# A change to a kernel

A Trainium2 kernel in raw Bass. Each change is traced through the code before it is run; then its result is given, and at the end why.

## The inputs

From the reference program:

~~~python
kernel_name = 'mk_adj_preln_d4_adj_r2_318d94'
~~~

The reference program's inputs, by name, type and shape:

~~~text
x: float32 [2048, 128]
adj: float32 [2048, 2048]
L1_gnn_W: float32 [128, 256]
L1_gnn_b: float32 [128]
L2_gnn_conv_w: float32 [7, 128, 128]
L2_gnn_conv_b: float32 [7, 128]
L2_gnn_pool_w: float32 [3, 128]
L2_gnn_bn_g: float32 [7, 128]
L2_gnn_bn_b: float32 [7, 128]
L3_gnn_weight: float32 [256, 128]
~~~

## The kernel

This version passes the check below. Parts that the changes do not touch are left out, as marked.

~~~python
import concourse.bass as bass
from concourse import mybir
from contextlib import ExitStack
F32 = mybir.dt.float32
F16 = mybir.dt.float16
BF16 = mybir.dt.bfloat16
I32 = mybir.dt.int32
U32 = mybir.dt.uint32
ALU = mybir.AluOpType
ACT = mybir.ActivationFunctionType
AX = mybir.AxisListType
P = 128
N0 = 2048
NL = [N0 >> l for l in range(4)]
TL = [n // P for n in NL]
QL = [max(1, n // 512) for n in NL]
CW = [min(512, n) for n in NL]
S = 2048.0
SY = 16.0
LN_EPS = 1e-5
BN_EPS = 1e-5
CLAMP = 9.0109139
GL = [0, 1, 2, 3, 2, 1, 0]
SPLIT = (1, 3)
RANKS_BEFORE = {3: 2, 4: 1, 5: 0}
class Banks:
    def __init__(self, full, free):
        self.full, self.free = full, free
        self.count = [0] * 8
        self.at = {}
        self.turn = {"aux": 0}
    def plan(self, stage, n, banks=None, first=0):
        for i in range(first, first + n):
            b = banks[i % len(banks)] if banks else 4 + self.turn["aux"] % 4
            if not banks:
                self.turn["aux"] += 1
            self.at[(stage, i)] = (b, self.count[b])
            self.count[b] += 1
    def bank(self, stage, i=0):
        return self.at[(stage, i)][0]
    def wait_free(self, pe, stage, i=0):
        b, nth = self.at[(stage, i)]
        if nth:
            pe.wait_ge(self.free[b], nth)
    def filled(self, ins, stage, i=0):
        ins.then_inc(self.full[self.at[(stage, i)][0]], 1)
    def wait_full(self, eng, stage, i=0):
        b, nth = self.at[(stage, i)]
        eng.wait_ge(self.full[b], nth + 1)
    def read(self, ins, stage, i=0):
        ins.then_inc(self.free[self.at[(stage, i)][0]], 1)
    def wait_read(self, eng, stage, i=0):
        b, nth = self.at[(stage, i)]
        eng.wait_ge(self.free[b], nth + 1)
class Steps:
    def __init__(self, eng, sem):
        self.eng, self.sem, self.n = eng, sem, 0
    def did(self, ins):
        ins.then_inc(self.sem, 1)
        self.n += 1
    def settle(self):
        self.eng.wait_ge(self.sem, self.n)
def graph_stack_kernel(nc, x, adj, sage_w, sage_b, conv_w, conv_b, pool_w, bn_g, bn_b, cat_w, out):
    ctx = ExitStack()
    with ctx:
        def sb(name, shape, dt=F32):
            return ctx.enter_context(nc.sbuf_tensor(name, shape, dt))
        sems = {}
        def sem(name):
            if name not in sems:
                sems[name] = ctx.enter_context(nc.semaphore(name))
            return sems[name]
        atp_dram = [nc.dram_tensor(f"adjT_part{j}", [N0, N0], F16).ap() for j in range(2)]
        a_dram = {l: nc.dram_tensor(f"a{l}_rows", [NL[l], NL[l]], F32).ap() for l in (1, 2)}
        at_dram = {l: nc.dram_tensor(f"a{l}T_rows", [NL[l], NL[l]], F32).ap() for l in (1, 2)}
        pay_dram = [nc.dram_tensor(f"features{l}", [NL[l], P], F32).ap() for l in range(3)]
        ps = ctx.enter_context(nc.psum_tensor("ps", [P, 8, 512], F32))
# ... lines 78 to 151 left out
        def lsel(l):
            return view(big, 64, [TL[l], NL[l + 1]]), view(big, 80, [TL[l], NL[l + 1]])
# ... lines 154 to 184 left out
        permf = sb("permf", [P, 8])
        full = [sem(f"bank{b}_full") for b in range(8)]
        free = [sem(f"bank{b}_free") for b in range(8)]
        bk = Banks(full, free)
        def between(g, n):
            return {1: {0: [("dnrow", 0)], 2: [("dnrow", 1)],
                        **{3 + i: [("nat", i // 2, i % 2)] for i in range(12)}},
                    2: {0: [("dnrow", 0), ("nat", 0, 0)], **{rt: [("nat", rt, 0)] for rt in range(1, 4)}},
                    3: {0: [("dnrow", 0), ("rankrow", 0)]},
                    4: {0: [("rankrow", 0)], 1: [("rankrow", 1)]},
                    5: {2 * q: [("rankrow", q)] for q in range(4)}}[g].get(n, [])
        def nat_in_pooling(l, t):
            return [(6 + t // 2, t % 2)] if l == 1 and t < 4 else []
        accs = [0, 1, 2, 3]
        bk.plan("setup", 1)
        bk.plan("pnorm", 1)
        bk.plan("msg", 4, accs)
        bk.plan("adjT", 64)
        bk.plan("csum0", 1)
        bk.plan("msg_nat", 1)
        bk.plan("csum1", 1)
        bk.plan("msg_nat", 3, first=1)
        bk.plan("prod1", 4, accs)
        for q, stage in enumerate(["dnrow0", "dnrow0", "hT1", "hT1", "dnrow0", "dnrow0", "hT1", "hT1"]):
            bk.plan(stage, 1, first=(0, 1, 0, 1, 2, 3, 2, 3)[q])
        bk.plan("out1", 4)
        def plan_gcn(g):
            q = QL[GL[g]]
            for c in range(q):
                if g == 0:
                    bk.plan("hT2", 1, [bk.bank("out1", 0)], first=c)
                    bk.plan("y0", 1, [bk.bank("out1", 1 + c % 2)], first=c)
                else:
                    bk.plan(f"y{g}", 1, first=c)
            if g in (1, 2, 3):
                bk.plan(f"rowsum{g}", 1)
            bk.plan(f"conv{g}", q, accs)
            if g == 6:
                bk.plan("dnrow0b", 4)
            elif g:
                for n in range(q * TL[GL[g]]):
                    for kind, *i in between(g, n):
                        if kind == "nat":
                            bk.plan(f"nat{GL[g]}_{i[0]}_{i[1]}", 1)
                        else:
                            bk.plan(f"dnrow{g}" if kind == "dnrow" else f"rankrow{RANKS_BEFORE[g]}", 1, first=i[0])
        def plan_pool(l):
            bk.plan(f"score{l}", QL[l], accs)
# ... lines 233 to 288 left out
 "cmp_used": [(l, TL[l] - 1) for l in levels],
# ... lines 290 to 303 left out
        def at(name, stage, n):
            before = 0
            for s, total in signals[name]:
                if s == stage:
                    return sem(name), before + n
                before += total
            raise KeyError((name, stage))
        def aux(stage, i=0):
            return ps[:, bk.bank(stage, i), :]
        def xin_of(g):
            return {0: hT, 1: feat1, 2: feat2, 3: feat3, 4: xin, 5: xin, 6: hT}[g]
        def z_of(g):
            return zT0 if GL[g] == 0 else zTs
        def bn_out(g):
            return {0: res[0], 1: res[1], 2: res[2], 3: zTs, 4: zTs, 5: zTs, 6: zT0}[g]
        def scratch(l):
            if l == 0:
                return srow0, cmp0, pay0, xs0
            return srow_s, cmp_s, pay_s, xs_s
        def blk(t):
            return slice((t % 4) * P, (t % 4 + 1) * P)
        def chunk_tiles(l, q):
            return range(4 * q, min(4 * q + 4, TL[l]))
        def normed(eng, s, c):
            if s:
                eng.wait_ge(*at("ln_h", s, 2 * c + 2))
            eng.wait_ge(*at("ln_h_act", s, 2 * c + 2 if s else 4 * c + 4))
        def ring_row_in(eng, it):
            eng.wait_ge(sem(f"row_in{it % 4}"), 16 * (it // 4 + 1))
        def sel_read(eng, l, c):
            if l == 1:
                bk.wait_read(eng, f"sel0_{c}_0")
                bk.wait_read(eng, f"sel0_{c}_1")
            else:
                bk.wait_read(eng, f"sel{l - 1}_{c}")
        def cmps(l, t):
            return 2 * (t + 1) - (1 if t == TL[l] - 1 else 0)
# ... lines 341 to 370 left out
            def pay_out(l):
                for q in range(QL[l]):
                    bk.wait_read(sp, f"pay{l}", q)
                sp.dma_start(pay_dram[l].rearrange("(t p) d -> p t d", p=P), scratch(l)[2][:, 0:TL[l], :])\
                    .then_inc(sem("pay_out"), 16)
# ... lines 376 to 385 left out
            def at_lo_in(jt):
                sp.dma_start(at_lo[:, jt:jt + 4, :],
                             atp_dram[1][jt * P:(jt + 4) * P, :].rearrange("(t p) k -> p t k", p=P))\
                    .then_inc(sem("at_lo_back"), 16)
# ... lines 390 to 448 left out
            def gather(dst, src, index, done):
                nc.gpsimd.indirect_dma_start(
                    out=dst, out_offset=None, in_=src,
                    in_offset=bass.IndirectOffsetOnAxis(index, 0)).then_inc(done, 16)
            def gather_features(l):
                pool.wait_ge(*at("pay_out", l, 16))
                for t in range(TL[l + 1]):
                    gather(scratch(l)[3][:, t, :], pay_dram[l], perm[l][:, t:t + 1].bitcast(U32), sem("xs_in"))
            def unit_diag(l, c):
                sel_read(pool, l, c)
                b = aT[l][:, c, c * P:(c + 1) * P]
                nc.gpsimd.affine_select(out=b, in_=b, compare_op=ALU.not_equal, fill=1.0,
                                        base=0, pattern=[[-1, P]], channel_multiplier=1)\
                    .then_inc(sem("unit"), 1)
# ... lines 463 to 467 left out
            def p0(c):
                return perm[0][:, c:c + 1].bitcast(U32)
            def gather_l0(rt):
                if rt >= 3:
                    bk.wait_full(pool, f"selL0_{rt - 3}", 3)
                gather(g_ring[rt % 3], adj, p0(rt), sem(f"g_in{rt % 3}"))
            def gather_b0(c):
                if c >= 2:
                    bk.wait_full(pool, f"selB0_{c - 2}", 3)
                for j in range(2):
                    gather(b_ring[c % 2][j], atp_dram[j], p0(c), sem(f"b_in{c % 2}"))
# ... lines 479 to 511 left out
        def _(act):
            def copy_out(stage, i, dst, src, **kw):
                bk.wait_full(act, stage, i)
                bk.read(nc.scalar.activation(dst, src, ACT.Copy, **kw), stage, i)
            def layernorm(s, behind=lambda c: None):
                def std(c):
                    cs = slice(4 * c, 4 * c + 4)
                    act.wait_ge(*at("ln_mv", s, 4 * c + 4))
                    nc.scalar.activation(lnp[:, 0, cs], mv[:, cs, 1], ACT.Sqrt,
                                         bias=eps[:, 2:3] if s in SPLIT else eps[:, 0:1],
                                         scale=1.0 / (S * S) if s in SPLIT else 1.0).then_inc(sem("ln_std"), 1)
                def rest(c):
                    act.wait_ge(*at("ln_r", s, c + 1))
                    for t in range(4 * c + (2 if s else 0), 4 * c + 4):
                        nc.scalar.activation(h_nat[:, t, :], x_nat[:, t, :], ACT.Relu,
                                             bias=lnp[:, 2, t:t + 1], scale=lnp[:, 1, t:t + 1])\
                            .then_inc(sem("ln_h_act"), 1)
                    if s in SPLIT:
                        normed(act, s, c)
                        nc.scalar.activation(xh[:, 4 * c:4 * c + 4, :], h_nat[:, 4 * c:4 * c + 4, :],
                                             ACT.Relu).then_inc(sem("x_hi"), 1)
                for c in range(4):
                    std(c)
                    rest(c)
                    behind(c)
# ... lines 537 to 556 left out
            for q in range(4):
                copy_out("msg", q, zT0[:, q * 512:(q + 1) * 512], ps[:, q, :])
            def hT_out(stage, scale, chunks=range(4)):
                for q in chunks:
                    bk.wait_full(act, stage, q)
                    bk.read(nc.scalar.activation(hT[:, q * 512:(q + 1) * 512], aux(stage, q), ACT.Relu, scale=scale),
                            stage, q)
            def product_out(stage):
                for q in range(4):
                    copy_out(stage, q, zT0[:, q * 512:(q + 1) * 512], ps[:, q, :], scale=1.0 / (S * S))
            def degree_root(l):
                act.wait_ge(*at("deg", l, 2))
                nc.scalar.activation(degs[:, 1, 0:TL[l]], degs[:, 0, 0:TL[l]], ACT.Sqrt)\
                    .then_inc(sem("deg_root"), 1)
            def dn_row_out(l, stage, chunks=None):
                for q in chunks or range(QL[l]):
                    copy_out(stage, q, dn_row[l][:, q * CW[l]:(q + 1) * CW[l]], aux(stage, q)[:, 0:CW[l]],
                             scale=1.0 / (S * SY) if l == 0 else 1.0)
            def natural(l, rt, q):
                if rt >= 2 and q == 0 and l == 1:
                    act.wait_ge(*at(f"a_out_{rt % 2}", l, 16 * (rt // 2)))
                copy_out(f"nat{l}_{rt}_{q}", 0, nst[l][rt][:, q * CW[l]:(q + 1) * CW[l]],
                         aux(f"nat{l}_{rt}_{q}")[:, 0:CW[l]])
            def conv(g):
                l, w = GL[g], CW[GL[g]]
                if g in (1, 2, 3):
                    degree_root(l)
                act.wait_ge(*at("dn", l, 1))
                if l == 0:
                    act.wait_ge(sem("dny"), 1)
                for q in range(QL[l]) if g else []:
                    bk.wait_full(act, f"y{g}", q)
                    ts = chunk_tiles(l, q)
                    for t in ts:
                        src = aux(f"y{g}", q)[:, blk(t)]
                        if l == 0:
                            nc.scalar.activation(xh[:, t, :], src, ACT.Copy, scale=dny[:, t:t + 1])\
                                .then_inc(sem("y_hi"), 1)
                        else:
                            ins = nc.scalar.activation(ys[:, t, :], src, ACT.Copy, scale=dn[l][:, t:t + 1])
                            if t == ts[-1]:
                                bk.read(ins, f"y{g}", q)
                if g == 6:
                    dn_row_out(0, "dnrow0b")
                for n in range(QL[l] * TL[l]) if l else []:
                    for kind, *i in between(g, n):
                        if kind == "nat":
                            natural(l, *i)
                        elif kind == "dnrow":
                            dn_row_out(l, f"dnrow{l}", i)
                        else:
                            up, q = RANKS_BEFORE[g], i[0]
                            copy_out(f"rankrow{up}", q, rank_row[up][:, q * CW[up]:(q + 1) * CW[up]],
                                     aux(f"rankrow{up}", q)[:, 0:CW[up]])
                act.wait_ge(*at("bn_mv", g, 1))
                nc.scalar.activation(bnp[:, 2:3], bnp[:, 1:2], ACT.Sqrt, bias=eps[:, 1:2])\
                    .then_inc(sem("bn_std"), 1)
                act.wait_ge(*at("bn_par", g, 1))
                for q in range(QL[l]):
                    sl = slice(q * w, (q + 1) * w)
                    nc.scalar.activation(bn_out(g)[:, sl], z_of(g)[:, sl], ACT.Identity,
                                         bias=bnp[:, 5:6], scale=bnp[:, 4:5]).then_inc(sem("bn"), 1)
            def pooling(l):
                cmp = scratch(l)[1]
                for t in range(TL[l]):
                    if t < TL[l] - 1:
                        b = (t + 1) * P
                        act.wait_ge(*at("cmp", l, cmps(l, t)))
                        if t:
                            act.wait_ge(*at("passed", l, t))
                        nc.scalar.activation(passed_junk[l][:, 0:NL[l] - b], cmp[t % 4][:, b:NL[l]], ACT.Copy,
                                             accum_out=passed[:, t:t + 1]).then_inc(sem("passed"), 1)
                    for rt, q in nat_in_pooling(l, t):
                        natural(l, rt, q)
                bk.wait_read(act, f"scol{l}")
                nc.scalar.activation(vals[:, 0:TL[l]], scol[:, 0:TL[l]], ACT.Tanh).then_inc(sem("vals"), 1)
                act.wait_ge(*at("vals", l, 1))
                pay = scratch(l)[2]
                for q in range(QL[l]):
                    bk.wait_full(act, f"pay{l}", q)
                    ts = chunk_tiles(l, q)
                    for t in ts:
                        ins = nc.scalar.activation(pay[:, t, 0:P], aux(f"pay{l}", q)[:, blk(t)],
                                                   ACT.Copy, scale=vals[:, t:t + 1])
                        if t == ts[-1]:
                            bk.read(ins, f"pay{l}", q)
            def kept_features(l):
                dst = {0: feat1, 1: feat2, 2: feat3}[l]
                for q in range(QL[l + 1]):
                    w = CW[l + 1]
                    copy_out(f"xs{l}", q, dst[:, q * w:(q + 1) * w], aux(f"xs{l}", q)[:, 0:w])
            layernorm(1)
            degree_root(0)
            dn_row_out(0, "dnrow0", [0, 1])
            hT_out("hT1", 1.0 / S, [0, 1])
            dn_row_out(0, "dnrow0", [2, 3])
            hT_out("hT1", 1.0 / S, [2, 3])
            product_out("prod1")
            def first_y(c):
                hT_out("hT2", 1.0, [c])
                bk.wait_full(act, "y0", c)
                nc.scalar.activation(xh[:, 4 * c:4 * c + 4, :], aux("y0", c).rearrange("p (a b) -> p a b", a=4),
                                     ACT.Copy).then_inc(sem("y_hi"), 1)
            layernorm(2, first_y)
            conv(0)
            pooling(0)
            def sel_l0(rt):
                for q in range(4):
                    bk.wait_full(act, f"selL0_{rt}", q)
                    nc.scalar.activation(sel_l[0][:, 4 * q:4 * q + 4, rt * P:(rt + 1) * P],
                                         aux(f"selL0_{rt}", q).rearrange("p (a b) -> p a b", a=4), ACT.Copy, scale=S)\
                        .then_inc(sem("sel_hi"), 1)
# ... lines 669 to 676 left out
            def sel0_out(c):
                if c == 0:
                    act.wait_ge(*at("pay_out", 0, 16))
                for half in range(2):
                    copy_out(f"sel0_{c}_{half}", 0, aT[1][:, c, half * 512:(half + 1) * 512],
                             ps[:, bk.bank(f"sel0_{c}_{half}"), :], scale=1.0 / (S * S))
            for rt in range(4):
                sel_l0(rt)
# ... lines 685 to 714 left out
            for g, l in ((3, 2), (4, 1), (5, 0)):
                up_natural(l)
                conv(g + 1)
            layernorm(3)
            hT_out("hT3", 1.0 / S)
            product_out("prod3")
        @block.vector
        def _(dve):
            own = Steps(dve, sem("dve_own"))
            V = nc.vector
# ... lines 725 to 727 left out
            def layernorm(s, ready, behind=lambda c: None):
                def moments(c):
                    ready(c)
                    for t in range(4 * c, 4 * c + 4):
                        own.did(V.bn_stats(stats[:, t, :], x_nat[:, t, :]))
                    own.settle()
                    for t in range(4 * c, 4 * c + 4):
                        V.bn_aggr(mv[:, t, :], stats[:, t, :]).then_inc(sem("ln_mv"), 1)
                def rest(c):
                    cs = slice(4 * c, 4 * c + 4)
                    dve.wait_ge(*at("ln_std", s, c + 1))
                    own.did(V.reciprocal(lnp[:, 1, cs], lnp[:, 0, cs]))
                    own.settle()
                    if s == 2:
                        own.did(V.tensor_tensor(lnp[:, 1, cs], lnp[:, 1, cs], dny[:, cs], ALU.mult))
                        own.settle()
                    V.scalar_tensor_tensor(lnp[:, 2, cs], mv[:, cs, 0], -1.0, lnp[:, 1, cs], ALU.mult, ALU.mult)\
                        .then_inc(sem("ln_r"), 1)
                    if s:
                        dve.wait_ge(*at("ln_r", s, c + 1))
                        for t in (4 * c, 4 * c + 1):
                            V.tensor_scalar(h_nat[:, t, :], x_nat[:, t, :], lnp[:, 1, t:t + 1],
                                            lnp[:, 2, t:t + 1], ALU.mult, ALU.add).then_inc(sem("ln_h"), 1)
                def low(c):
                    cs = slice(4 * c, 4 * c + 4)
                    dve.wait_ge(*at("x_hi", s, c + 1))
                    V.scalar_tensor_tensor(xl[:, cs, :].rearrange("p a b -> p (a b)"),
                                           h_nat[:, cs, :].rearrange("p a b -> p (a b)"), 0.0,
                                           xh[:, cs, :].rearrange("p a b -> p (a b)"), ALU.max, ALU.subtract)\
                        .then_inc(sem("x_lo"), 1)
                for c in range(4):
                    moments(c)
                    if c and s in SPLIT:
                        low(c - 1)
                    rest(c)
                    if c:
                        behind(c - 1)
                if s in SPLIT:
                    low(3)
                behind(3)
            bk.wait_read(dve, "setup")
            own.did(V.tensor_scalar(neg_g[:, :], cols[:, 7:14], -1.0, None, ALU.mult))
            V.tensor_tensor(degs[:, 0, 0:3], cols[:, 21:24], cols[:, 21:24], ALU.mult).then_inc(sem("pool_sq"), 1)
            bk.wait_read(dve, "pnorm")
            own.did(V.reciprocal(rnorm[:, 0:3], rnorm[:, 3:6]))
            layernorm(0, lambda c: dve.wait_ge(sem("x_in"), 16))
            for it in range(16):
                for q in range(4):
                    u = 4 * it + q
                    dve.wait_ge(sem("at_hi"), u + 1)
                    dst = [a[:, 4 * q:4 * q + 4, it * P:(it + 1) * P] for a in atp]
                    bk.read(V.scalar_tensor_tensor(dst[1], aux("adjT", u).rearrange("p (a b) -> p a b", a=4), S,
                                                   dst[0], ALU.mult, ALU.subtract), "adjT", u)
                if it % 2 and it < 15:
                    V.reduce_sum(rows[:, it:it + 1], ring[it % 4], axis=AX.X).then_inc(sem("rows_dve"), 1)
            def inverse_sums(part, ts):
                stage = f"csum{part}"
                bk.wait_full(dve, stage)
                bk.read(V.tensor_copy(csum[:, 0, ts], aux(stage)[:, ts]), stage)
                bk.wait_read(dve, stage)
                own.did(V.tensor_scalar(csum[:, 1, ts], csum[:, 0, ts], 0.0, None, ALU.is_equal))
                own.settle()
                own.did(V.tensor_tensor(csum[:, 0, ts], csum[:, 0, ts], csum[:, 1, ts], ALU.add))
# ... lines 791 to 807 left out
            def degrees(l):
# ... lines 809 to 818 left out
                own.settle()
                V.tensor_scalar(degs[:, 2, 0:n], degs[:, 0, 0:n], 0.0, None, ALU.is_gt).then_inc(sem("deg"), 1)
                dve.wait_ge(*at("deg", l, 1))
                V.tensor_scalar(degs[:, 0, 0:n], degs[:, 0, 0:n], 1e-30, None, ALU.max).then_inc(sem("deg"), 1)
                dve.wait_ge(*at("deg_root", l, 1))
                own.did(V.reciprocal(degs[:, 1, 0:n], degs[:, 1, 0:n]))
# ... lines 825 to 827 left out
                if l == 0:
                    V.tensor_scalar(dny[:, :], dn[0][:, :], SY, None, ALU.mult).then_inc(sem("dny"), 1)
            def dn_blocks(l, stage):
                for q in range(QL[l]):
# ... lines 832 to 839 left out
            def add_sage(q):
                bk.wait_full(dve, "out1", q)
                xc = x_nat[:, 4 * q:4 * q + 4, :].rearrange("p a b -> p (a b)")
                bk.read(V.tensor_tensor(biased, aux("out1", q).rearrange("p (a b) -> p a b", a=4),
                                        sageb.unsqueeze(1).to_broadcast([P, 4, P]), ALU.add), "out1", q)
                bk.wait_read(dve, "out1", q)
                V.scalar_tensor_tensor(xc, biased.rearrange("p a b -> p (a b)"), 0.0, xc, ALU.max, ALU.add)\
                    .then_inc(sem("x_out1"), 1)
                dve.wait_ge(sem("x_out1"), q + 1)
            dve.wait_ge(sem("dny"), 1)
            def first_y_low(c):
                dve.wait_ge(*at("y_hi", 0, c + 1))
                bk.read(V.tensor_tensor(xl[:, 4 * c:4 * c + 4, :], aux("y0", c).rearrange("p (a b) -> p a b", a=4),
                                        xh[:, 4 * c:4 * c + 4, :], ALU.subtract), "y0", c)
            layernorm(2, add_sage, first_y_low)
            def conv(g, stage_dn):
                l, w = GL[g], CW[GL[g]]
                if g == 6:
                    for q in range(4):
                        dve.wait_ge(*at("y_hi", g, 4 * q + 4))
                        dve.wait_ge(sem("dny"), 1)
                        for t in chunk_tiles(0, q):
                            ins = V.scalar_tensor_tensor(xl[:, t, :], aux(f"y{g}", q)[:, blk(t)], dny[:, t:t + 1],
                                                         xh[:, t, :], ALU.mult, ALU.subtract)
                        bk.read(ins, f"y{g}", q)
                if g == 6:
                    dn_blocks(0, "dnrow0b")
                if g in RANKS_BEFORE:
                    up = RANKS_BEFORE[g]
                    for q in range(QL[up]):
                        if q:
                            bk.wait_full(dve, f"rankrow{up}", q - 1)
                        for t in chunk_tiles(up, q):
                            V.tensor_scalar(rank_diag[:, t % 4, :], ident16[:, :], rank[up][:, t:t + 1], None,
                                            ALU.mult).then_inc(sem("rank_diag"), 1)
                def scaled(q):
                    bk.wait_read(dve, stage_dn, q)
                    bk.wait_full(dve, f"conv{g}", q)
                    sl = slice(q * w, (q + 1) * w)
                    z = z_of(g)[:, sl]
                    bk.read(V.tensor_tensor(z, ps[:, q, 0:w], dn_row[l][:, sl], ALU.mult), f"conv{g}", q)
                    bk.wait_read(dve, f"conv{g}", q)
                    if g == 6:
                        V.tensor_scalar(z, z, cols[:, g:g + 1], None, ALU.add).then_inc(sem("z"), 1)
                    else:
                        V.tensor_scalar(z, z, cols[:, g:g + 1], 0.0, ALU.add, ALU.max).then_inc(sem("z"), 1)
                    dve.wait_ge(*at("z", g, q + 1))
                    own.did(V.bn_stats(bnst[:, q, :], z))
                for q in range(QL[l]):
                    scaled(q)
                own.settle()
                V.bn_aggr(bnp[:, 0:2], bnst[:, 0:QL[l], :]).then_inc(sem("bn_mv"), 1)
                dve.wait_ge(*at("bn_std", g, 1))
                own.did(V.reciprocal(bnp[:, 3:4], bnp[:, 2:3]))
                own.settle()
                own.did(V.tensor_tensor(bnp[:, 6:7], bnp[:, 3:4], neg_g[:, g:g + 1], ALU.mult))
                own.did(V.tensor_tensor(bnp[:, 4:5], bnp[:, 3:4], cols[:, 7 + g:8 + g], ALU.mult))
                own.settle()
                V.scalar_tensor_tensor(bnp[:, 5:6], bnp[:, 0:1], bnp[:, 6:7], cols[:, 14 + g:15 + g],
                                       ALU.mult, ALU.add).then_inc(sem("bn_par"), 1)
            def pooling(l):
                n, w = NL[l], CW[l]
                srow, cmp = scratch(l)[0:2]
                V.tensor_scalar(pool_b, ones[:, :], cols[:, 21 + l:22 + l], rnorm[:, l:l + 1], ALU.mult, ALU.mult)\
                    .then_inc(sem("pool_b"), 1)
                for q in range(QL[l]):
                    bk.wait_full(dve, f"score{l}", q)
                    bk.read(V.tensor_scalar(srow[:, q * w:(q + 1) * w], ps[:, q, 0:w], CLAMP, -CLAMP,
                                            ALU.min, ALU.max), f"score{l}", q)
                for q in range(QL[l]):
                    bk.wait_read(dve, f"score{l}", q)
                bk.wait_full(dve, f"scol{l}")
                bk.read(V.tensor_copy(scol[:, 0:TL[l]], aux(f"scol{l}")[:, 0:TL[l]]), f"scol{l}")
                bk.wait_read(dve, f"scol{l}")
                dve.wait_ge(sem("index_col"), 3)
                for t in range(TL[l]):
                    m, tie, a, b = cmp[t % 4], ties[t % 2], t * P, (t + 1) * P
                    if t >= 2:
                        dve.wait_ge(*at("cmp", l, cmps(l, t - 2)))
                    if t >= 4:
                        dve.wait_ge(*at("cmp_used", l, t - 3))
                        dve.wait_ge(*at("passed", l, t - 3))
                    own.did(V.scalar_tensor_tensor(tie, srow[:, a:b], scol[:, t:t + 1], below,
                                                   ALU.is_equal, ALU.mult))
                    if b < n:
                        V.tensor_scalar(m[:, b:n], srow[:, b:n], scol[:, t:t + 1], None, ALU.is_le)\
                            .then_inc(sem("cmp"), 1)
                    own.settle()
                    V.scalar_tensor_tensor(m[:, a:b], srow[:, a:b], scol[:, t:t + 1], tie, ALU.is_lt, ALU.add)\
                        .then_inc(sem("cmp"), 1)
                last = TL[l] - 1
                dve.wait_ge(*at("passed", l, last))
                own.did(V.tensor_tensor(passed[:, 0:last], later[:, 16 - TL[l]:15], passed[:, 0:last], ALU.subtract))
                own.did(V.memset(passed[:, last:last + 1], 0.0))
                own.settle()
                bk.wait_full(dve, f"rank{l}")
                bk.read(V.tensor_tensor(rank[l][:, :], aux(f"rank{l}")[:, 0:TL[l]], passed[:, 0:TL[l]], ALU.add),
                        f"rank{l}")
                bk.wait_read(dve, f"rank{l}")
                dve.wait_ge(*at("iota", l, 1))
                iota, hot = (iota16, hot0) if l == 0 else (iota_s, hot_s)
                k = NL[l + 1]
                for t in range(TL[l]):
                    if t >= 4:
                        dve.wait_ge(*at("hot_used", l, t - 3))
                    V.tensor_scalar(hot[t % 4][:, 0:k], iota[:, 0:k], rank[l][:, t:t + 1], None, ALU.is_equal)\
                        .then_inc(sem("hot"), 1)
                bk.wait_full(dve, f"perm{l}")
                if l == 0:
                    own.did(V.tensor_copy(permf[:, :], aux("perm0")[:, 0:8]))
                bk.read(V.tensor_copy(perm[l][:, :], aux(f"perm{l}")[:, 0:TL[l + 1]]), f"perm{l}")
            conv(0, "dnrow0")
            pooling(0)
            def sel_l0(rt):
                dve.wait_ge(sem(f"g_in{rt % 3}"), 16 * (rt // 3 + 1))
                g = g_ring[rt % 3]
                V.scalar_tensor_tensor(g, iota16, permf[:, rt:rt + 1], g, ALU.is_equal, ALU.add)\
                    .then_inc(sem("g_unit"), 1)
            def sel_l0_low(rt):
                for q in range(4):
                    dve.wait_ge(sem("sel_hi"), 4 * rt + q + 1)
                    dst = [a[:, 4 * q:4 * q + 4, rt * P:(rt + 1) * P] for a in sel_l]
                    bk.read(V.scalar_tensor_tensor(dst[1], aux(f"selL0_{rt}", q).rearrange("p (a b) -> p a b", a=4),
                                                   S, dst[0], ALU.mult, ALU.subtract), f"selL0_{rt}", q)
# ... lines 964 to 1033 left out
            def add_unet(q):
                bk.wait_full(dve, "unet_nat", q)
                xc = x_nat[:, 4 * q:4 * q + 4, :].rearrange("p a b -> p (a b)")
                bk.read(V.tensor_tensor(xc, aux("unet_nat", q), xc, ALU.add), "unet_nat", q)
                bk.wait_read(dve, "unet_nat", q)
# ... lines 1039 to 1044 left out
        def _(pe):
            T = nc.tensor
            def transposes(stage, q, src, n):
                bk.wait_free(pe, stage, q)
                for i in range(n):
                    ins = T.transpose(aux(stage, q)[:, i * P:(i + 1) * P], src(i), ident[:, :])
                bk.filled(ins, stage, q)
# ... lines 1052 to 1059 left out
            for it in range(16):
# ... lines 1061 to 1080 left out
                if it < 15:
                    ins.then_inc(sem("row_used_pe"), 1)
            def column_sums(part, jts):
                pe.wait_ge(sem("colacc"), 16)
                bk.wait_free(pe, f"csum{part}")
                for jt in jts:
                    ins = T.matmul(aux(f"csum{part}")[:, jt:jt + 1], colacc[:, jt * P:(jt + 1) * P], ones[:, 0:1],
                                   start=True, stop=True)
                bk.filled(ins, f"csum{part}")
            def to_natural(stage, ready, src, l, chunks=None):
                for q in chunks or range(QL[l]):
                    ready(q)
                    transposes(stage, q, lambda i: src[:, (4 * q + i) * P:(4 * q + i + 1) * P],
                               len(chunk_tiles(l, q)))
            def h_transposed_chunk(s, q):
                normed(pe, s, q)
                transposes(f"hT{s}", q, lambda i: h_nat[:, 4 * q + i, :], 4)
            def h_transposed(s):
                for q in range(4):
                    h_transposed_chunk(s, q)
            def repeat_dn(l, stage, chunks=None):
                for q in chunks or range(QL[l]):
                    pe.wait_ge(*at("dn_blocks", stage, chunk_tiles(l, q)[-1] + 1))
                    bk.wait_free(pe, stage, q)
                    bk.filled(T.matmul(aux(stage, q)[:, 0:CW[l]], ones[:, :],
                                       diag[:, 0:len(chunk_tiles(l, q)), :].rearrange("p a b -> p (a b)"),
                                       start=True, stop=True), stage, q)
            def product(stage, ready, correction, passes, ahead=lambda c: None, hooks={}):
                for q in range(4):
                    bk.wait_free(pe, stage, q)
                def step(k, pairs, start=False, stop=False, only=range(4)):
                    for n, (j, xx) in enumerate(pairs):
                        for q in only:
                            ins = T.matmul(ps[:, q, :], xx[:, k, :], atp[j][:, k, q * 512:(q + 1) * 512],
                                           start=start and n == 0, stop=stop and n == len(pairs) - 1,
                                           skip_group_check=True)
                            if stop and n == len(pairs) - 1:
                                bk.filled(ins, stage, q)
                for s, (wait, pairs) in enumerate(passes):
                    wait()
                    last = s == len(passes) - 1
                    for c in range(3 if last else 4):
                        if s == 0:
                            ready(c)
                        a = 4 * c
                        if s == 0 and c == 0:
                            step(0, pairs, start=True)
                            a = 1
                        if s == 0 and c < 3:
                            with pe.Fori(a, 4 * c + 2) as k:
                                step(k, pairs)
                            ahead(c + 1)
                            a = 4 * c + 2
                        with pe.Fori(a, 4 * c + 4) as k:
                            step(k, pairs)
                        for hook in hooks.get((s, c), []):
                            hook()
                if s == 0:
                    ready(3)
                for q in range(4):
                    with pe.Fori(12, 15) as k:
                        step(k, pairs, only=[q])
                    for k in range(4 * q, 4 * q + 4):
                        for xx in (xh, xl):
                            T.matmul(ps[:, q, blk(k)], xx[:, k, :], correction[:, :],
                                     start=False, stop=False, skip_group_check=True)
                    step(15, pairs, stop=True, only=[q])
            both = [(0, xh), (0, xl), (1, xh)]
            def x_ready(s):
                def wait(c):
                    pe.wait_ge(*at("x_hi", s, c + 1))
                    pe.wait_ge(*at("x_lo", s, c + 1))
                return wait
            column_sums(0, range(0, 4))
            to_natural("msg_nat", lambda q: bk.wait_read(pe, "msg", q), zT0, 0, [0])
            column_sums(1, range(4, 16))
            to_natural("msg_nat", lambda q: bk.wait_read(pe, "msg", q), zT0, 0, [1, 2, 3])
            for q in range(4):
                bk.wait_read(pe, "adjT", 60 + q)
            pe.wait_ge(sem("at_hi"), 64)
            product("prod1", x_ready(1), minus_s, [(lambda: None, both)], hooks={
                (0, 0): [lambda: repeat_dn(0, "dnrow0", [0])],
                (0, 1): [lambda: repeat_dn(0, "dnrow0", [1]), lambda: h_transposed_chunk(1, 0),
                         lambda: h_transposed_chunk(1, 1), lambda: repeat_dn(0, "dnrow0", [2])],
                (0, 2): [lambda: repeat_dn(0, "dnrow0", [3]), lambda: h_transposed_chunk(1, 2),
                         lambda: h_transposed_chunk(1, 3)]})
            def dense_out(s, w1, w2):
                for q in range(4):
                    bk.wait_read(pe, f"hT{s}", q)
                    bk.wait_read(pe, f"prod{s}", q)
                    bk.wait_free(pe, f"out{s}", q)
                    for t in range(4 * q, 4 * q + 4):
                        o, c = aux(f"out{s}", q)[:, blk(t)], slice(t * P, (t + 1) * P)
                        T.matmul(o, hT[:, c], w1, start=True, stop=False)
                        ins = T.matmul(o, zT0[:, c], w2, start=False, stop=True)
                    bk.filled(ins, f"out{s}", q)
            pe.wait_ge(sem("sagewT"), 1)
            dense_out(1, sagewT[:, 0:128], sagewT[:, 128:256])
            pe.wait_ge(sem("w_in"), 16)
            def natural(l, rt, q):
                transposes(f"nat{l}_{rt}_{q}", 0, lambda i: aT[l][:, 4 * q + i, rt * P:(rt + 1) * P],
                           len(chunk_tiles(l, q)))
            def row_sums(l):
# ... lines 1184 to 1186 left out
                if l < 3:
                    pe.wait_ge(*at("asum", l, TL[l] - 2))
                first = asum[l] if l < 3 else aT[l][:, 0, :]
                bk.wait_free(pe, f"rowsum{l}")
                for t in range(TL[l]):
                    sl = slice(t * P, (t + 1) * P)
                    o = aux(f"rowsum{l}")[:, t:t + 1]
                    T.matmul(o, first[:, sl], ones[:, 0:1], start=True, stop=False)
                    ins = T.matmul(o, aT[l][:, TL[l] - 1, sl], ones[:, 0:1], start=False, stop=True)
                bk.filled(ins, f"rowsum{l}")
            def conv(g, ready, passes=None):
                l, w = GL[g], CW[GL[g]]
                def y(q):
                    ready(q)
                    bk.wait_free(pe, f"y{g}", q)
                    for t in chunk_tiles(l, q):
                        ins = T.matmul(aux(f"y{g}", q)[:, blk(t)], xin_of(g)[:, t * P:(t + 1) * P], cw[:, g, :],
                                       start=True, stop=True)
                    bk.filled(ins, f"y{g}", q)
                if l == 0:
                    y(0)
                    hooks = {(0, 3): [lambda: repeat_dn(0, "dnrow0b", [0])],
                             (1, 0): [lambda: repeat_dn(0, "dnrow0b", [1])],
                             (1, 1): [lambda: repeat_dn(0, "dnrow0b", [2])],
                             (1, 2): [lambda: repeat_dn(0, "dnrow0b", [3])]} if g == 6 else {}
                    product(f"conv{g}", lambda c: bk.wait_read(pe, f"y{g}", c), plus_s,
                            passes or [(lambda: None, both)], y, hooks)
                    return
                for q in range(QL[l]):
                    y(q)
                if g in (1, 2, 3):
                    row_sums(l)
                def rank_rows(q):
                    up = RANKS_BEFORE[g]
                    ts = chunk_tiles(up, q)
                    pe.wait_ge(*at("rank_diag", up, ts[-1] + 1))
                    bk.wait_free(pe, f"rankrow{up}", q)
                    bk.filled(T.matmul(aux(f"rankrow{up}", q)[:, 0:CW[up]], ones16[:, :],
                                       rank_diag[:, 0:len(ts), :].rearrange("p a b -> p (a b)"),
                                       start=True, stop=True), f"rankrow{up}", q)
                for q in range(QL[l]):
                    bk.wait_free(pe, f"conv{g}", q)
                for q in range(QL[l]):
                    bk.wait_read(pe, f"y{g}", q)
                for q in range(QL[l]):
                    for k in range(TL[l]):
                        last = k == TL[l] - 1
                        if last:
                            for kk in chunk_tiles(l, q):
                                T.matmul(ps[:, q, blk(kk)], ys[:, kk, :], ident[:, :], start=False, stop=False,
                                         skip_group_check=True)
                        ins = T.matmul(ps[:, q, 0:w], ys[:, k, :], aT[l][:, k, q * w:(q + 1) * w],
                                       start=(k == 0), stop=last, skip_group_check=True)
                        if last:
                            bk.filled(ins, f"conv{g}", q)
                        for kind, *i in between(g, q * TL[l] + k):
                            if kind == "nat":
                                natural(l, *i)
                            elif kind == "dnrow":
                                repeat_dn(l, f"dnrow{l}", i)
                            else:
                                rank_rows(*i)
            def pooling(l):
                srow, cmp = scratch(l)[0:2]
                w = CW[l]
                pe.wait_ge(*at("pool_b", l, 1))
                for q in range(QL[l]):
                    pe.wait_ge(*at("bn", l, q + 1))
                    bk.wait_free(pe, f"score{l}", q)
                    bk.filled(T.matmul(ps[:, q, 0:w], pool_b, res[l][:, q * w:(q + 1) * w], start=True, stop=True),
                              f"score{l}", q)
                bk.wait_free(pe, f"scol{l}")
                for t in range(TL[l]):
                    bk.wait_read(pe, f"score{l}", t // 4)
                    ins = T.transpose(aux(f"scol{l}")[:, t:t + 1], srow[0:1, t * P:(t + 1) * P], ident[0:1, 0:1])
                bk.filled(ins, f"scol{l}")
                bk.wait_free(pe, f"rank{l}")
                for t in range(TL[l]):
                    pe.wait_ge(*at("cmp", l, cmps(l, t)))
                    for u in range(t, TL[l]):
                        ins = T.matmul(aux(f"rank{l}")[:, u:u + 1], cmp[t % 4][:, u * P:(u + 1) * P], ones_bf[:, :],
                                       start=(t == 0 and u == 0), stop=(t == TL[l] - 1 and u == TL[l] - 1),
                                       skip_group_check=True)
                    if t < TL[l] - 1:
                        ins.then_inc(sem("cmp_used"), 1)
                    else:
                        bk.filled(ins, f"rank{l}")
                    for rt, q in nat_in_pooling(l, t):
                        natural(l, rt, q)
                hot = hot0 if l == 0 else hot_s
                pe.wait_ge(sem("index_col"), 3)
                bk.wait_free(pe, f"perm{l}")
                for t in range(TL[l]):
                    pe.wait_ge(*at("hot", l, t + 1))
                    for u in range(TL[l + 1]):
                        ins = T.matmul(aux(f"perm{l}")[:, u:u + 1], hot[t % 4][:, u * P:(u + 1) * P],
                                       index16[:, t:t + 1], start=(t == 0 and u == 0),
                                       stop=(t == TL[l] - 1 and u == TL[l + 1] - 1), skip_group_check=True)
                    if t < TL[l] - 1:
                        ins.then_inc(sem("hot_used"), 1)
                bk.filled(ins, f"perm{l}")
                to_natural(f"pay{l}", lambda q: None, res[l], l)
            def features_transposed(l):
                pe.wait_ge(*at("xs_in", l, 16 * TL[l + 1]))
                for q in range(QL[l + 1]):
                    transposes(f"xs{l}", q, lambda i: scratch(l)[3][:, 4 * q + i, :], len(chunk_tiles(l + 1, q)))
            def h2_ready(q):
                h_transposed_chunk(2, q)
                bk.wait_read(pe, "hT2", q)
            conv(0, h2_ready)
            pooling(0)
            def sel_l0(rt):
                pe.wait_ge(sem("g_unit"), rt + 1)
                for q in range(4):
                    transposes(f"selL0_{rt}", q, lambda i: g_ring[rt % 3][:, (4 * q + i) * P:(4 * q + i + 1) * P], 4)
            def sel_b0(c):
                pe.wait_ge(sem(f"b_in{c % 2}"), 32 * (c // 2 + 1))
                for q in range(4):
                    bk.wait_free(pe, f"selB0_{c}", q)
                    o = aux(f"selB0_{c}", q).bitcast(F16)
                    for i in range(8):
                        k = 8 * (q % 2) + i
# ... lines 1309 to 1311 left out
            def sel_product(c, halves, ks=(0, 16)):
                if ks[0] == 0:
                    for q in range(4):
                        bk.wait_read(pe, f"selB0_{c}", q)
                    for half in halves:
                        bk.wait_free(pe, f"sel0_{c}_{half}")
                def step(k, start=False, stop=False):
                    for n, (jb, jl) in enumerate(((0, 0), (0, 1), (1, 0))):
                        for half in halves:
                            ins = T.matmul(ps[:, bk.bank(f"sel0_{c}_{half}"), :], sel_b[c % 3][jb][:, k, :],
                                           sel_l[jl][:, k, half * 512:(half + 1) * 512],
                                           start=start and n == 0, stop=stop and n == 2, skip_group_check=True)
                            if stop and n == 2:
                                bk.filled(ins, f"sel0_{c}_{half}")
                first, last = ks[0] == 0, ks[1] == 16
                if first:
                    step(0, start=True)
                with pe.Fori(ks[0] + first, ks[1] - last) as k:
                    step(k)
                if last:
                    step(15, stop=True)
            for rt in range(4):
                sel_l0(rt)
# ... lines 1335 to 1352 left out
            for l in (1, 2, 3):
                conv(l, lambda q: bk.wait_read(pe, f"xs{l - 1}", q))
                if l == 3:
                    break
# ... lines 1357 to 1378 left out
            for g, l in ((3, 2), (4, 1), (5, 0)):
# ... lines 1380 to 1396 left out
                if l == 0:
                    conv(6, lambda q: bk.wait_read(pe, "upin0", q),
                         [(lambda: pe.wait_ge(sem("at_hi_back"), 64), both[:2]),
                          (lambda: pe.wait_ge(sem("at_lo_back"), 64), both[2:])])
                else:
                    conv(g + 1, lambda q: bk.wait_read(pe, f"upin{l}", q))
            to_natural("unet_nat", lambda q: pe.wait_ge(*at("bn", 6, q + 1)), zT0, 0)
            product("prod3", x_ready(3), minus_s, [(lambda: None, both)])
# ... lines 1405 to 1407 left out
_INS = ["x", "adj", "L1_gnn_W", "L1_gnn_b", "L2_gnn_conv_w", "L2_gnn_conv_b", "L2_gnn_pool_w",
        "L2_gnn_bn_g", "L2_gnn_bn_b", "L3_gnn_weight"]
def kernel(**inputs):
# ... lines 1411 to 1416 left out
    for name in _INS:
        a = _np.ascontiguousarray(inputs[name])
        arrays[f"in_{name}"] = a
        args.append(nc.dram_tensor(f"in_{name}", a.shape, _mybir.dt.from_np(a.dtype), kind="ExternalInput").ap())
    args.append(nc.dram_tensor("out", (N0, P), F32, kind="ExternalOutput").ap())
# ... lines 1422 to 1425 left out
~~~

## The check

Each version is built for the chip and then run in the instruction-level simulator with its race detector on. The run must end, and the outputs must be finite and agree with the reference within bounds. A version can fail by a data race, a semaphore race, a deadlock, NaN or inf, wrong values, a read of memory that it has not written, or a refusal by the build. The simulator fills memory that was never written with NaN and refuses most reads of bytes that still belong to an earlier tile.

## Change 1, to the kernel above

~~~diff
--- before.py
+++ after.py
@@ -205,8 +205,8 @@
         bk.plan("csum1", 1)
         bk.plan("msg_nat", 3, first=1)
         bk.plan("prod1", 4, accs)
-        for q, stage in enumerate(["dnrow0", "dnrow0", "hT1", "hT1", "dnrow0", "dnrow0", "hT1", "hT1"]):
-            bk.plan(stage, 1, first=(0, 1, 0, 1, 2, 3, 2, 3)[q])
+        for q, stage in enumerate(["dnrow0", "hT1", "hT1", "dnrow0"] * 2):
+            bk.plan(stage, 1, first=(0, 0, 1, 1, 2, 2, 3, 3)[q])
         bk.plan("out1", 4)
         def plan_gcn(g):
             q = QL[GL[g]]
@@ -647,10 +647,10 @@
                     copy_out(f"xs{l}", q, dst[:, q * w:(q + 1) * w], aux(f"xs{l}", q)[:, 0:w])
             layernorm(1)
             degree_root(0)
-            dn_row_out(0, "dnrow0", [0, 1])
-            hT_out("hT1", 1.0 / S, [0, 1])
-            dn_row_out(0, "dnrow0", [2, 3])
-            hT_out("hT1", 1.0 / S, [2, 3])
+            for q in (0, 2):
+                dn_row_out(0, "dnrow0", [q])
+                hT_out("hT1", 1.0 / S, [q, q + 1])
+                dn_row_out(0, "dnrow0", [q + 1])
             product_out("prod1")
             def first_y(c):
                 hT_out("hT2", 1.0, [c])
@@ -757,14 +757,10 @@
                         .then_inc(sem("x_lo"), 1)
                 for c in range(4):
                     moments(c)
-                    if c and s in SPLIT:
-                        low(c - 1)
                     rest(c)
-                    if c:
-                        behind(c - 1)
-                if s in SPLIT:
-                    low(3)
-                behind(3)
+                    if s in SPLIT:
+                        low(c)
+                    behind(c)
             bk.wait_read(dve, "setup")
             own.did(V.tensor_scalar(neg_g[:, :], cols[:, 7:14], -1.0, None, ALU.mult))
             V.tensor_tensor(degs[:, 0, 0:3], cols[:, 21:24], cols[:, 21:24], ALU.mult).then_inc(sem("pool_sq"), 1)
@@ -1105,7 +1101,7 @@
                     bk.filled(T.matmul(aux(stage, q)[:, 0:CW[l]], ones[:, :],
                                        diag[:, 0:len(chunk_tiles(l, q)), :].rearrange("p a b -> p (a b)"),
                                        start=True, stop=True), stage, q)
-            def product(stage, ready, correction, passes, ahead=lambda c: None, hooks={}):
+            def product(stage, ready, correction, passes, ahead=lambda c, part: None, hooks={}):
                 for q in range(4):
                     bk.wait_free(pe, stage, q)
                 def step(k, pairs, start=False, stop=False, only=range(4)):
@@ -1129,8 +1125,10 @@
                         if s == 0 and c < 3:
                             with pe.Fori(a, 4 * c + 2) as k:
                                 step(k, pairs)
-                            ahead(c + 1)
-                            a = 4 * c + 2
+                            ahead(c + 1, 0)
+                            step(4 * c + 2, pairs)
+                            ahead(c + 1, 1)
+                            a = 4 * c + 3
                         with pe.Fori(a, 4 * c + 4) as k:
                             step(k, pairs)
                         for hook in hooks.get((s, c), []):
@@ -1159,11 +1157,10 @@
                 bk.wait_read(pe, "adjT", 60 + q)
             pe.wait_ge(sem("at_hi"), 64)
             product("prod1", x_ready(1), minus_s, [(lambda: None, both)], hooks={
-                (0, 0): [lambda: repeat_dn(0, "dnrow0", [0])],
-                (0, 1): [lambda: repeat_dn(0, "dnrow0", [1]), lambda: h_transposed_chunk(1, 0),
-                         lambda: h_transposed_chunk(1, 1), lambda: repeat_dn(0, "dnrow0", [2])],
-                (0, 2): [lambda: repeat_dn(0, "dnrow0", [3]), lambda: h_transposed_chunk(1, 2),
-                         lambda: h_transposed_chunk(1, 3)]})
+                (0, 1): [lambda: repeat_dn(0, "dnrow0", [0]), lambda: h_transposed_chunk(1, 0),
+                         lambda: h_transposed_chunk(1, 1), lambda: repeat_dn(0, "dnrow0", [1])],
+                (0, 2): [lambda: repeat_dn(0, "dnrow0", [2]), lambda: h_transposed_chunk(1, 2),
+                         lambda: h_transposed_chunk(1, 3), lambda: repeat_dn(0, "dnrow0", [3])]})
             def dense_out(s, w1, w2):
                 for q in range(4):
                     bk.wait_read(pe, f"hT{s}", q)
@@ -1203,14 +1200,20 @@
                         ins = T.matmul(aux(f"y{g}", q)[:, blk(t)], xin_of(g)[:, t * P:(t + 1) * P], cw[:, g, :],
                                        start=True, stop=True)
                     bk.filled(ins, f"y{g}", q)
+                def y_ahead(c, part):
+                    if g == 0 and part == 0:
+                        h_transposed_chunk(2, c)
+                    elif part:
+                        y(c)
                 if l == 0:
-                    y(0)
+                    y_ahead(0, 0)
+                    y_ahead(0, 1)
                     hooks = {(0, 3): [lambda: repeat_dn(0, "dnrow0b", [0])],
                              (1, 0): [lambda: repeat_dn(0, "dnrow0b", [1])],
                              (1, 1): [lambda: repeat_dn(0, "dnrow0b", [2])],
                              (1, 2): [lambda: repeat_dn(0, "dnrow0b", [3])]} if g == 6 else {}
                     product(f"conv{g}", lambda c: bk.wait_read(pe, f"y{g}", c), plus_s,
-                            passes or [(lambda: None, both)], y, hooks)
+                            passes or [(lambda: None, both)], y_ahead, hooks)
                     return
                 for q in range(QL[l]):
                     y(q)
@@ -1290,10 +1293,7 @@
                 pe.wait_ge(*at("xs_in", l, 16 * TL[l + 1]))
                 for q in range(QL[l + 1]):
                     transposes(f"xs{l}", q, lambda i: scratch(l)[3][:, 4 * q + i, :], len(chunk_tiles(l + 1, q)))
-            def h2_ready(q):
-                h_transposed_chunk(2, q)
-                bk.wait_read(pe, "hT2", q)
-            conv(0, h2_ready)
+            conv(0, lambda q: bk.wait_read(pe, "hT2", q))
             pooling(0)
             def sel_l0(rt):
                 pe.wait_ge(sem("g_unit"), rt + 1)
~~~

### Trace

1. Hunks in diff order.
 - Plan: the PSUM bank order for `dnrow0`/`hT1` becomes dnrow 0, hT 0, hT 1, dnrow 1, dnrow 2, hT 2, hT 3, dnrow 3 on the rotating banks 4 to 7.
 - Scalar engine: the copy-outs of `dnrow0` and `hT1` are reordered.
 - Vector `layernorm`: `low(c)` and `behind(c)` now run in trip c, instead of one trip later. Semaphores touched are `x_hi`, `x_lo`, `y_hi` and bank frees.
 - `product`: `ahead` takes a part. Step 4c+2 leaves the loop and stands between two `ahead` calls.
 - `prod1` hooks: the repeats of `dn` move to (0,1) and (0,2).
 - Tensor `conv`: `y_ahead` splits the `hT2` transposes from `y`.
 - `h2_ready` is replaced by a lambda that waits only for the `hT2` read.

2. Bank plan against issue order. PE hooks at (0,1) issue dnrow 0, hT 0, hT 1, dnrow 1, and those at (0,2) issue dnrow 2, hT 2, hT 3, dnrow 3. ACT with q = 0 does `dn_row_out [0]`, `hT_out [0, 1]`, `dn_row_out [1]`, and with q = 2 the same for 2, 3. All three sequences agree. The eight stages cover each of the four aux banks twice, and the second user of a bank, for example dnrow 2 after dnrow 0, waits for a read that ACT issues earlier. ACT reads in the order PE fills, so these hunks close no cycle among themselves. `dn_blocks` is partly left out, so its waits on the diag slots are not judged.

3. Does `low(c)` in trip c block for s = 1 or 3? It waits `at("x_hi", s, c + 1)`. ACT issues x_hi in `rest(c)` after `normed(act, s, c)`, which needs ln_h 2c+2 and ln_h_act 2c+2. The ln_h increments come from vector `rest(c)`, which is now just ahead of `low(c)`, and ln_h_act comes from ACT itself. For c = 0: mv, std, ln_r 1, ln_h 2, x_hi 1, then low(0). For c = 3 the same holds with x_hi 4. ACT's std(c+1) waits for ln_mv 4c+8, which vector supplies after `low(c)`. ACT has already issued x_hi c+1 by then, so the chain runs forward. The cost is only lost overlap.

4. `product` steps. For c = 0 in pass 0: step 0 with start, a = 1, Fori(1, 2) is k = 1, then ahead(1, 0), step 2, ahead(1, 1), a = 3, Fori(3, 4) is k = 3. For c = 1: Fori(4, 6), step 6, Fori(7, 8). For c = 2: Fori(8, 10), step 10, Fori(11, 12). Every k from 0 to 11 is done once, and 12 to 15 follow as before. In a later non-last pass a stays 4c. The default `lambda c, part: None` suits prod1 and prod3. For g = 6 part 0 does nothing and part 1 calls `y(c)`, the earlier behaviour apart from one extra step before it.

5. `conv(0)`: `y_ahead(0, 0)` runs `h_transposed_chunk(2, 0)`, which waits for `normed(pe, 2, 0)` and fills hT2 0. `y_ahead(0, 1)` calls y(0), which waits for the hT2 0 read and then `bk.wait_free(pe, "y0", 0)`. The chunk transposes are thus still present for c = 0 and, through `ahead`, for c = 1, 2, 3. Nothing is lost from `h2_ready`.

6. What must be read before y0 0 may be written? The plan says `bk.plan("y0", 1, [bk.bank("out1", 1 + c % 2)], first=c)`, where q is the `c`-range over QL[0] = 4. `plan` is called with `first=c`, n = 1 and a one-element bank list, so the bank is that element. Hence y0 0 shares the bank of out1 1, y0 1 that of out1 2, y0 2 that of out1 1 again, and hT2 every time that of out1 0. `out1` takes four successive aux turns, so these banks are distinct. If out1 1 has count n in its bank, y0 0 has count at least n+1, and `wait_free` waits for free ≥ that count. Each planned use has one read increment, so the threshold cannot be met until out1 1 has been read.

7. Who reads out1 1? The only reader printed is vector `add_sage(1)`: `bk.read(V.tensor_tensor(biased, aux("out1", q)...), "out1", q)`. It is called as `ready(1)` inside `moments(1)` of `layernorm(2, add_sage, first_y_low)`.

8. Trip 0 of that vector layernorm after the change: `moments(0)` calls add_sage(0) and so frees out1 0. Then `rest(0)` gives ln_r 1 and ln_h 2. s = 2 is not in `SPLIT`, so `low` is skipped. Then `behind(0)` is `first_y_low(0)`: `dve.wait_ge(*at("y_hi", 0, c + 1))`, that is, the first increment of stage 0 of y_hi. `moments(1)` stands after this wait in the vector queue.

9. Who raises y_hi to that value? ACT `first_y(0)`, the `behind` of its layernorm(2): it copies hT2 0 out, then `bk.wait_full(act, "y0", 0)`, then the activation with `.then_inc(sem("y_hi"), 1)`. Full for y0 0 comes from PE y(0), which by step 6 stands at `wait_free` until out1 1 is read by add_sage(1). That in turn stands behind the y_hi wait on the vector queue. The loop is: vector waits for ACT, ACT for PE, PE for vector.

10. Can another y_hi increment or out-of-order issue break it? The other y_hi increments on ACT are in conv(6), long after in ACT's own program. The vector queue is strict FIFO, and a semaphore wait on it holds what follows. Before the change, `behind(c - 1)` ran after `moments(c)` and `rest(c)`: add_sage(1) preceded first_y_low(0), and add_sage(2) preceded first_y_low(1). That one-trip delay was exactly what freed the bank. hT2 0 itself gets through, since out1 0 is read in moments(0).

11. Remaining places: first_y_low(3) and the y0 2 and 3 reuse of banks would follow reads of y0 0 and 1, but they are never reached. No earlier failure shows in prod1 on the printed lines.

12. Weighing: the cycle of steps 8 and 9 holds on every schedule and stops the kernel in the second layernorm, before any output is compared. The forecast is that vector, scalar and tensor engines will stand waiting on each other and the run will not end.

Verdict before the run: it deadlocks (chance of passing: 3 in 100).

### Result

The version deadlocked.

~~~text
DeadlockException: Deadlock detected!
simulate(): machine quiescent with 46 timeline(s) still parked — deadlock:
  core 0 I-127: parked on SemWait { wait: SyncWait { sync_type: semaphore, id: 114, ant_name: Some("bank6_free"), wait_mode: sem_ge_imm, wait_value: Some(24), wait_reg: None }, receive_overhead_ns: 0 }
  core 0 I-1814: parked on SemWait { wait: SyncWait { sync_type: semaphore, id: 168, ant_name: Some("y_hi"), wait_mode: sem_ge_imm, wait_value: Some(1), wait_reg: None }, receive_overhead_ns: 7 }
  core 0 I-347: parked on SemWait { wait: SyncWait { sync_type: semaphore, id: 145, ant_name: Some("bn"), wait_mode: sem_ge_imm, wait_value: Some(4), wait_reg: None }, receive_overhead_ns: 35 }
[cut]
~~~

## Trying a fix

Steps 6 to 9 found this. `y_hi` at 1 is vector's wait in `first_y_low(0)`; PE's bank wait is cut. A repair must free `y0` 0 from `add_sage(1)`: bank of `out1` 0, already read, keeps `behind(c)` in trip c.

~~~diff
--- before.py
+++ after.py
@@ -214,5 +214,5 @@
                 if g == 0:
                     bk.plan("hT2", 1, [bk.bank("out1", 0)], first=c)
-                    bk.plan("y0", 1, [bk.bank("out1", 1 + c % 2)], first=c)
+                    bk.plan("y0", 1, [bk.bank("out1", 0)], first=c)
                 else:
                     bk.plan(f"y{g}", 1, first=c)
~~~

`hT2` and `y0` now alternate on one bank in plan and issue order. `y(c)` already waits for the read of `hT2` c, and `ready(c)` for that of `y0` c before the next transposes, so no wait points forward. Later counts follow from `plan`. The risk is a left-out line that relies on the old banks, or a fault in the reordered `dn_blocks` that the early stop hid; both seem unlikely. Chance of passing: 88 in 100.

The patched version passed the check.

The run confirms that the bank change ends the deadlock and that the moved `low(c)` and `behind(c)` run to the end; the patched version was not run on a chip. The patch cures the fault and keeps all of change 1. It gives up the two banks that `y0` alternated on. On the printed lines it adds no order, since `y(c)` and `ready(c)` already wait for those reads. No other place needs mending there. The try's "must" is too strict: running `behind(c)` after `moments(c + 1)`, as before the change, also puts the read of `out1` 1 ahead of the vector wait, but it takes back that part of change 1. Its "reordered `dn_blocks`" is inexact too: the diff moves `repeat_dn` and `dn_row_out` and does not edit `dn_blocks`.

## Why change 1 failed

The rule comes from the code: `wait_free` holds a PSUM fill until every earlier planned use of that bank has been read. Before the change `behind(c - 1)` followed `moments(c)`, so the read that frees the bank stood ahead of the vector wait that needs it. A chip would hang too: these are real semaphore waits, and the Trainium skill's hang page names unsatisfiable waits as a cause.

The trace in hindsight. The forecast of a deadlock was right, and steps 6 to 9 decided it. Two details are wrong. Step 12's "second layernorm" is miscounted: `layernorm(2)` is the third, after stages 0 and 1. Step 10 places the other `y_hi` increments on ACT in `conv(6)`, but `first_y(1)` to `first_y(3)` raise it as well; they come after `first_y(0)` in ACT's program, so they cannot break the cycle.

Recounted from the printed plan, each aux bank has 20 uses before `out1`, so `y0` 0 waits for 21 reads on bank 5, which fits step 6.

Step 2 left the diag-slot waits of `dn_blocks` open because those lines are partly left out. The patched version keeps the new `dnrow0` order and passes, so in the simulator they do not block. No second fault showed.

To carry over. When a wait is moved ahead of other work on an in-order queue, list what the awaited producer itself waits for, here the read of a PSUM bank that it reuses, and check that nothing it needs, directly or through another engine, stands behind the moved wait.
